# A change to a kernel

A Trainium2 kernel in raw Bass. Each change is traced through the code before it is run; then its result is given, and at the end why.

## The inputs

The reference program's inputs, by name, type and shape:

~~~text
x: float32 [8, 256, 128]
ctx_1024: float32 [8, 256, 128]
L0_attn_W_qkv: float32 [384, 128]
L0_attn_b_qkv: float32 [384]
L0_attn_W_out: float32 [128, 128]
L0_attn_b_out: float32 [128]
L0_xattn_Wq: float32 [128, 128]
L0_xattn_bq: float32 [128]
L0_xattn_Wk: float32 [128, 128]
L0_xattn_bk: float32 [128]
L0_xattn_Wv: float32 [128, 128]
L0_xattn_bv: float32 [128]
L0_ffn_scores: float32 [512, 8]
L0_ffn_expert_weights: float32 [512, 2]
L0_ffn_top_experts: int32 [512, 2]
L0_ffn_w1: float32 [128, 1024]
L0_ffn_w2: float32 [1024, 128]
L1_attn_W_qkv: float32 [384, 128]
L1_attn_b_qkv: float32 [384]
L1_xattn_Wq: float32 [128, 128]
L1_xattn_bq: float32 [128]
L1_xattn_Wk: float32 [128, 128]
L1_xattn_bk: float32 [128]
L1_xattn_Wv: float32 [128, 128]
L1_xattn_bv: float32 [128]
L1_xattn_Wo: float32 [128, 128]
L1_xattn_bo: float32 [128]
L1_ffn_routing_token: float32 [128]
L1_ffn_gamma_l: float32 [128]
L1_ffn_w1_l: float32 [64, 128]
L1_ffn_b1_l: float32 [64]
L1_ffn_w2_l: float32 [128, 64]
L1_ffn_b2_l: float32 [128]
L1_ffn_gamma_h: float32 [128]
L1_ffn_w1_h: float32 [512, 128]
L1_ffn_b1_h: float32 [512]
L1_ffn_w2_h: float32 [128, 512]
L1_ffn_b2_h: float32 [128]
~~~

## The kernel

This version passes the check below. Parts that the changes do not touch are left out, as marked.

~~~python
import concourse.bass as bass
from concourse import mybir
from contextlib import ExitStack
import numpy as np
fp32 = mybir.dt.float32
bf16 = mybir.dt.bfloat16
int32 = mybir.dt.int32
ALU = mybir.AluOpType
ACT = mybir.ActivationFunctionType
AX = mybir.AxisListType
B, S, D = 8, 256, 128
P = 128
NT = S // P
H, DH = 16, 8
HP = H // 2
ROWS = P // 2
MAXROW = ROWS - 2
UW = DH + 1
TERMS = ((0, 0), (0, 1), (0, 2), (1, 0), (1, 1), (2, 0))
STACKED = 16 * 2 * len(TERMS)
G = 4
NG = H // G
EPS = 1e-5
L = 4
FT = 4
NF = 8
NC = 5
KEFF = 144.0
TOPK = 128
JUST_BELOW = -1e-37
NEVER_ABOVE = 3e38
BLOCKS = (25, 24)
LEVEL0 = 62.0
RANKED = 5
TOP = 80.0
LN2 = float(np.log(2.0))
KV_AT = {-2: (15, 15, 15), -1: (1, 4, 7, 10, 13)}
FIRST = (0, 1, B, B + 1, B + 2)
AHEAD = 2
# ... lines 40 to 52 stand in the diff
def build(nc, t):
    ctx = ExitStack()
    with ctx:
        def sb(name, shape, dt=fp32):
            return ctx.enter_context(nc.sbuf_tensor(name + "_sb", shape, dt))
        def ps(name, shape, dt=fp32):
            return ctx.enter_context(nc.psum_tensor(name, shape, dt))
        def sem(name):
            return ctx.enter_context(nc.semaphore(name))
        x_all = sb("x_all", [P, B * NT, D])
        ctxT = sb("ctxT", [P, B * S])
        ident = sb("ident", [P, P])
        ident_bf = sb("ident_bf", [P, P], bf16)
        minus_half = sb("minus_half", [P, FT])
        one_rows = sb("one_rows", [2, S], bf16)
        w_att = sb("w_att", [P, L, 4, D])
        b_qkv = sb("b_qkv", [P, L, 3])
        bv_cols = sb("bv_cols", [P, 2, P])
        b_vo = sb("b_vo", [P, L, 2, D])
        stats = sb("stats", [P, 2, NT, 6])
        mv = sb("mv", [P, 2, NT, 2])
        rstd = sb("rstd", [P, 2, NT])
        xn = sb("xn", [P, 2, NT, D])
        xnT = sb("xnT", [P, 2, S])
        qkf = sb("qkf", [P, 2, 2, S])
        rest = sb("rest", [P, 2, S])
        parts = sb("parts", [P, 2, 2, 3, S], bf16)
        stack = sb("stack", [P, 3, 2, HP, S], bf16)
        def max_rows(s3, a):
            return stack[MAXROW::ROWS, s3, a]
        v_aug = sb("v_aug", [P, 4, NT, H, 32])
        negmax = sb("negmax", [P, 2, NT, H], bf16)
        maxrow = sb("maxrow", [DH, 2, 2, S], bf16)
        probT = sb("probT", [P, 8, NT, S])
        uT = sb("uT", [P, 2, 2, S])
        den_inv = sb("den_inv", [P, H, 2])
        o_tok = sb("o_tok", [P, 2, NT, D])
        oT = sb("oT", [P, 2, S])
# ... lines 91 to 171 left out
        xnT_psum, xnT_ready, qk_psum, qk_ready = sem("xnT_psum"), sem("xnT_ready"), sem("qk_psum"), sem("qk_ready")
        part1_ready, rest_ready, parts_ready = sem("part1_ready"), sem("rest_ready"), sem("parts_ready")
        v_psum, v_ready = sem("v_psum"), sem("v_ready")
        bv_ready, fold_psum, bias_folded = sem("bv_ready"), sem("fold_psum"), sem("bias_folded")
        stacked, first_keys = [sem(f"stacked{i}") for i in range(3)], sem("first_keys")
        s1_psum, max_ready, maxT_psum, maxT_ready = sem("s1_psum"), sem("max_ready"), sem("maxT_psum"), sem("maxT_ready")
        max_in = [[sem(f"max_in{i}{hf}") for hf in range(2)] for i in range(3)]
# ... lines 179 to 189 left out
        f_xnT_psum, f_xnT_ready, f_h_psum, f_h_ready, f_y_psum, f_wsum_ready, f_x = (
            sem("f_xnT_psum"), sem("f_xnT_ready"), sem("f_h_psum"), sem("f_h_ready"), sem("f_y_psum"), sem("f_wsum_ready"), sem("f_x"))
# ... lines 192 to 211 left out
        def layer(n):
            return WORK[n][0]
# ... lines 214 to 217 left out
        def mid(n):
            return sum(IS_MID[:n])
# ... lines 220 to 225 left out
        def v_count(n):
            return sum(l != CROSS for l, b in WORK[:n + 1])
        def in_middle(n):
            return B + AHEAD <= n < MID_END
        def ahead(i, d):
            return [i + d] if in_middle(i + d) else []
# ... lines 232 to 241 left out
        def many(n):
            return n if n < B else B + LAST_AT.index(n)
        def first_bank(c):
            if H * B <= c < H * (B + 1):
                return s1_ps[2] if c % 2 else s1_ps[(mid(FFN_STEP) + 1) % 2]
# ... lines 247 to 254 left out
        def max_bank(n, hf):
            return (peek_bf if n == B else prep_bf)[0:DH, hf if n == B else 0, :]
# ... lines 257 to 262 left out
        def split(eng, m):
            n, u, w = m, m % 2, item(m) % 2
            eng.wait_ge(qk_ready, 2 * item(m) + 2)
            if m >= 1:
                eng.wait_ge(parts_ready, m)
            if m >= 2:
                wait_stacked(eng, m - 2)
            eng.tensor_copy(parts[:, u, :, 0, :], qkf[:, w]).then_inc(part1_ready, 1)
            eng.wait_ge(part1_ready, n + 1)
            eng.tensor_tensor(rest[:, :, :], qkf[:, w], parts[:, u, :, 0, :], ALU.subtract).then_inc(rest_ready, 1)
            eng.tensor_tensor(parts[:, u, :, 1, :], qkf[:, w], parts[:, u, :, 0, :], ALU.subtract).then_inc(rest_ready, 1)
            eng.wait_ge(rest_ready, 2 * n + 2)
            eng.tensor_tensor(parts[:, u, :, 2, :], rest[:, :, :], parts[:, u, :, 1, :], ALU.subtract).then_inc(parts_ready, 1)
            eng.wait_ge(parts_ready, n + 1)
# ... lines 277 to 335 left out
        def _(pool):
# ... lines 337 to 356 left out
            def add_bias(m):
                n = item(m)
                l = layer(n)
# ... lines 360 to 363 left out
            def value_bias(n):
                pool.wait_ge(xn_ready, n + 1)
                x2 = x_all[:, tiles(n), :]
                pool.tensor_tensor(x2, x2, b_vo[:, CAUSAL, 0:1, :].broadcast_to([P, NT, D]), ALU.add).then_inc(value_biased, 1)
# ... lines 368 to 387 left out
                rs, rn, var = z_rstd[:, b, :], rnorm[:, b, :], z_mv[:, b, :, 1]
                pool.tensor_scalar(rs, var, EPS, None, ALU.add).then_inc(rn_step, 1)
                pool.wait_ge(rn_step, 6 * b + 1)
                pool.tensor_tensor(rs, rs, minus_half[:, 0:NT], ALU.pow).then_inc(rn_step, 1)
                pool.wait_ge(rn_step, 6 * b + 2)
                pool.wait_ge(s_raw_ready, NT * (b + 1))
                pool.tensor_tensor(s_tok[:, b, :], s_raw[:, b, :], rs, ALU.mult).then_inc(s_tok_ready, 1)
                pool.tensor_tensor(rn, var, rs, ALU.mult).then_inc(rn_step, 1)
                pool.wait_ge(rn_step, 6 * b + 3)
                pool.tensor_tensor(rn, rn, rs, ALU.mult).then_inc(rn_step, 1)
                pool.wait_ge(rn_step, 6 * b + 4)
                pool.tensor_scalar(rn, rn, float(D), 1e-24, ALU.mult, ALU.max).then_inc(rn_step, 1)
                pool.wait_ge(rn_step, 6 * b + 5)
                pool.tensor_tensor(rn, rn, minus_half[:, 0:NT], ALU.pow).then_inc(rn_step, 1)
                pool.wait_ge(rn_step, 6 * b + 6)
                pool.tensor_tensor(xr_scale[:, b, :], rn, rs, ALU.mult).then_inc(rn_ready, 1)
            def light_bias_(b):
                if b == 0:
                    pool.wait_ge(d_in, 96)
                pool.wait_ge(xr_ready, b + 1)
                x2 = x_all[:, last_tiles(b), :]
                pool.tensor_tensor(x2, x2, d_b2[:, 1:2, :].broadcast_to([P, NT, D]), ALU.add).then_inc(light_bias, 1)
            def xr_last():
                b = B - 1
                pool.wait_ge(rn_ready, B)
                pool.wait_ge(xrT_psum, b - 1)
                for k in range(NT):
                    i = pool.tensor_scalar(xr[:, b % 2, k, :], x_all[:, last_tiles(b).start + k, :], z_mv[:, b, k, 0:1], xr_scale[:, b, k:k + 1],
                                           ALU.subtract, ALU.mult)
                i.then_inc(xr_ready, 1)
            def f_rstd_step():
                pool.wait_ge(f_mv_ready, FT)
                pool.tensor_scalar(f_rstd[:, :], f_mv[:, :, 1], EPS, None, ALU.add).then_inc(f_rstd_ready, 1)
                pool.wait_ge(f_rstd_ready, 1)
                pool.tensor_tensor(f_rstd[:, :], f_rstd[:, :], minus_half[:, :], ALU.pow).then_inc(f_rstd_ready, 1)
            for lo in MANY:
                if lo == B:
# ... lines 425 to 434 stand in the diff
                        rstd_step_(1)
                        clear_stack(1)
                        clear_stack(2)
                        load_first_keys()
                    elif 2 <= n < B or n >= B + AHEAD_C:
                        rstd_step_(item(n))
                    add_bias(n)
                    if lo == B and n >= lo + 5:
                        z_norms(n - lo - 5)
                    if lo == B and n >= lo + 6:
                        light_bias_(n - lo - 6)
                    if n not in FIRST:
                        split(pool, n)
                    if lo == 0 and B // 2 > n - 3 >= 0:
                        v_ctx_bias(2 * (n - 3))
                        v_ctx_bias(2 * (n - 3) + 1)
            for b in range(3, B):
                z_norms(b)
                if b < B - 1:
                    light_bias_(b - 1)
            xr_last()
            light_bias_(B - 2)
            light_bias_(B - 1)
            for b in range(B):
                pool.wait_ge(heavy_copied, b + 1)
                h2 = heavy[:, NT * b:NT * b + NT, :]
                pool.tensor_tensor(h2, h2, d_b2[:, 0:1, :].broadcast_to([P, NT, D]), ALU.add).then_inc(heavy_ready, 1)
        @block.scalar
        def _(act):
            def exps(n, h):
                c = H * n + h
                act.wait_ge(s2_psum, c + 1)
                if c >= 8:
                    act.wait_ge(pv_psum, c // G - 1)
                act.activation(probT[:, c % 8], s2_ps[c % 2][:, :, :], ACT.Exp, scale=DH ** -0.5).then_inc(exp_ready, 1)
            def xnT_copy(n):
                bank = pv_ps[0] if in_middle(n) else prep_ps
                act.wait_ge(xnT_psum, n + 1)
                if n >= 2:
                    if layer(n - 2) == CROSS:
                        act.wait_ge(qk_psum, n - 1)
                    else:
                        act.wait_ge(v_psum, v_count(n - 2))
                act.activation(xnT[:, n % 2, :], bank[:, 0, :], ACT.Copy).then_inc(xnT_ready, 1)
            def qk_copy(n):
                act.wait_ge(qk_psum, n + 1)
                if n >= 2:
                    if IS_MID[n - 2]:
                        act.wait_ge(sc_psum, mid(n - 2) + 1)
                    else:
                        act.wait_ge(parts_ready, many(n - 2) + 1)
                if n == 0:
                    act.wait_ge(w_in, 48)
                for a in range(1 if layer(n) == CROSS else 2):
                    act.activation(qkf[:, n % 2, a, :], prep_ps[:, a, :], ACT.Identity,
                                   bias=b_qkv[:, layer(n), a:a + 1]).then_inc(qk_ready, 2 if layer(n) == CROSS else 1)
# ... lines 491 to 495 left out
            def max_copy(n, hf):
                act.wait_ge(maxT_psum, 2 * n + hf + 1)
                if n >= 2:
                    act.wait_ge(max_in[(n - 2) % 3][hf], 16 * ((n - 2) // 3 + 1))
                act.activation(maxrow[:, n % 2, hf, :], max_bank(n, hf)[:, 0:S], ACT.Copy).then_inc(maxT_ready, 1)
            def place_max(n, hf):
                u, s3 = n % 2, n % 3
                act.wait_ge(maxT_ready, 2 * n + hf + 1)
                act.dma_start(max_rows(s3, 0)[:, HP // 2 * hf:HP // 2 * (hf + 1), :], maxrow[:, u, hf, :]).then_inc(max_in[s3][hf], 16)
# ... lines 505 to 509 left out
            def v_copy(m):
                n = item(m)
                act.wait_ge(v_psum, v_count(n))
# ... lines 513 to 516 left out
                act.activation(v_aug[:, m % 4, :, :, 0:DH].rearrange("p t h d -> p (t h) d"),
                               prep_ps[:, 0, :].rearrange("p (h d) -> p h d", d=DH), ACT.Copy).then_inc(v_ready, 1)
            def v_copy_one(n):
                r = mid(n)
                act.wait_ge(v_psum, v_count(n))
                if r >= 2:
                    act.wait_ge(o1_psum, r - 1)
                act.activation(v_one[:, r % 2].rearrange("p t d -> p (t d)"), pv_ps[1][:, 0, :], ACT.Copy).then_inc(v_ready, 1)
            def v_copy_ahead(m):
                act.wait_ge(v_psum, v_count(item(m)))
                act.wait_ge(pv_psum, NG * (m - 3))
                act.activation(v_aug[:, m % 4, :, :, 0:DH].rearrange("p t h d -> p (t h) d"),
                               pv_ps[1][:, 0, :].rearrange("p (h d) -> p h d", d=DH), ACT.Copy).then_inc(v_ready, 1)
# ... lines 530 to 542 left out
                act.activation(d_hT[:, q % 2, f, :], up_bank(c), ACT.Gelu, bias=d_b1[:, f:f + 1]).then_inc(d_h_ready, 1)
            def oT_copy(n):
                act.wait_ge(oT_psum, n + 1)
                if n >= 2:
                    act.wait_ge(y_psum, n - 1)
                act.activation(oT[:, n % 2, :], out_ps[:, 0:S], ACT.Copy).then_inc(oT_ready, 1)
            def softmax_exps(n):
                r = mid(n)
                act.wait_ge(bias_ready, r + 1)
                if r >= 2:
                    act.wait_ge(probT_psum, r - 1)
                for k in range(NT):
                    w = P if layer(n) == CAUSAL and k == 0 else S
                    act.activation(prob[:, r % 2, k, 0:w], s1_ps[r % 2][:, k, 0:w], ACT.Exp, bias=negbias[:, r % 2, k:k + 1],
                                   scale=D ** -0.5, accum_out=den[:, r % 2, k:k + 1]).then_inc(prob_ready, 1)
            def probT_copy(n):
                r = mid(n)
                w = 3 * P if layer(n) == CAUSAL else 4 * P
                act.wait_ge(probT_psum, r + 1)
                if r >= 2:
                    act.wait_ge(o1_psum, r - 1)
                act.activation(probT1[:, r % 2, 0:w], s2_ps[r % 2][:, :, :].rearrange("p t q -> p (t q)")[:, 0:w],
                               ACT.Copy).then_inc(probT_ready, 1)
            def f_xnT_copy():
                act.wait_ge(f_xnT_psum, 1)
                act.activation(f_xnT[:, :], pv_ps[1][:, :, :].rearrange("p t q -> p (t q)"), ACT.Copy).then_inc(f_xnT_ready, 1)
            def expert_gelus(first, end):
                for f in range(first, end):
                    act.wait_ge(f_h_psum, f + 1)
                    act.activation(f_hT[:, f, :], s2_ps[f % 2][:, :, :].rearrange("p t q -> p (t q)"),
                                   ACT.Gelu_apprx_tanh).then_inc(f_h_ready, 1)
            def load_ctx(part):
                half = slice(part * B * S // 2, (part + 1) * B * S // 2)
                act.dma_start(ctxT[:, half], t["ctxT"][:, half]).then_inc(ctx_in[part], 16)
            act.wait_ge(x_in[0], 16)
            load_ctx(0)
            load_ctx(1)
# ... lines 580 to 585 stand in the diff
                            u_copy(B - 1)
                        if i == FFN_STEP:
                            f_xnT_copy()
# ... lines 589 to 611 stand in the diff
                for i in steps_of(lo):
                    x = prepared(i, lo)
                    for h in range(H):
                        if has(i, lo):
                            exps(i, h)
                        if h == 1 and has(i - 1, lo):
                            u_copy(i - 1)
                        if h == 3 and has(i, lo) and i != B:
                            max_copy(i, 1)
                        if h == 4 and has(i, lo) and i != B:
                            place_max(i, 1)
                        if h == 3 and x is not None:
                            xnT_copy(x)
                        for _ in range(KV_AT.get(i, ()).count(h)):
                            kv_copy(kv_done)
                            kv_done += 1
                        if h == 7 and x is not None:
                            qk_copy(x)
                        if (i, h) == (-3, 7):
                            value_biases()
                        if h == 11 and has(i + 1, lo):
                            max_copy(i + 1, 0)
                        if h == 12 and has(i + 1, lo):
                            place_max(i + 1, 0)
                        if h == 11 and has(i - 1, lo):
                            oT_copy(i - 1)
                        if h == 15 and x is not None and has(i + 3, lo):
                            v_copy(i + 3)
                        if h == 0 and lo == B and has(i - 3, lo):
                            xrT_copy(i - 3 - B)
            def shift_exp(j):
                act.wait_ge(shifted_ready, j + 1)
                act.activation(e_row[:, :], shifted[:, :], ACT.Exp).then_inc(e_ready, 1)
            def branch_copies(q):
                for b in (2 * q, 2 * q + 1):
                    act.wait_ge(d_y_psum, 2 * b + 1)
                    act.activation(heavy[:, NT * b:NT * b + NT, :], heavy_bank(b), ACT.Copy).then_inc(heavy_copied, 1)
# ... lines 649 to 672 left out
        def _(dve):
# ... lines 674 to 679 left out
            def ln_stats(n):
                u, l = n % 2, layer(n)
                if l == 0 and n % 2 == 0:
                    dve.wait_ge(x_in[n // 2], 16)
                if l == CROSS:
                    dve.wait_ge(x_ready, batch(n) + 1)
                if l == CAUSAL:
                    dve.wait_ge(x_mid, mid(place_of(CROSS, batch(n))) + 1)
                    if batch(n) < FT // NT:
                        dve.wait_ge(f_x, FT)
                if l == LAST:
                    dve.wait_ge(x_mid, mid(place_of(CAUSAL, batch(n))) + 1)
                for k in range(NT):
                    dve.bn_stats(stats[:, u, k, :], x_all[:, tiles(n).start + k, :]).then_inc(stats_ready, 1)
                for k in range(NT):
                    dve.wait_ge(stats_ready, NT * n + k + 1)
                    dve.bn_aggr(mv[:, u, k, :], stats[:, u, k, :]).then_inc(mv_ready, 1)
# ... lines 697 to 711 left out
            def row_max(n, h):
                c = H * n + h
                dve.wait_ge(s1_psum, c + 1)
                if h == 0 and n >= 2:
                    dve.wait_ge(maxT_psum, 2 * (n - 1))
# ... lines 717 to 729 left out
            def residual(n):
                dve.wait_ge(y_psum, n + 1)
                dve.wait_ge(biased, n + 1)
                x2 = x_all[:, tiles(item(n)), :]
                dve.tensor_tensor(x2, out_ps[:, 0:S].rearrange("p (t d) -> p t d", d=D), x2, ALU.add).then_inc(x_ready, 1)
            def softmax_bias(n):
                r = mid(n)
                sc = s1_ps[r % 2]
                dve.wait_ge(sc_psum, r + 1)
                if layer(n) == CAUSAL:
                    for k in range(NT):
                        dve.tensor_tensor(sc[:, k, k * P:(k + 1) * P], sc[:, k, k * P:(k + 1) * P], causal[:, :],
                                          ALU.add).then_inc(mask_step, 1)
                    dve.wait_ge(mask_step, NT * sum(l == CAUSAL for l, b in WORK[:n + 1]))
                    dve.tensor_reduce(negbias_raw[:, r % 2, 0:1], sc[:, 0, 0:P], axis=AX.X, op=ALU.max,
                                      negate=True).then_inc(negmax1_ready, 1)
                    dve.tensor_reduce(negbias_raw[:, r % 2, 1:2], sc[:, 1, :], axis=AX.X, op=ALU.max,
                                      negate=True).then_inc(negmax1_ready, 1)
                else:
                    dve.tensor_reduce(negbias_raw[:, r % 2, :], sc[:, :, :], axis=AX.X, op=ALU.max,
                                      negate=True).then_inc(negmax1_ready, 2)
                dve.wait_ge(negmax1_ready, 2 * (r + 1))
                if r >= 2:
                    dve.wait_ge(prob_ready, NT * (r - 1))
                dve.tensor_scalar(negbias[:, r % 2, :], negbias_raw[:, r % 2, :], D ** -0.5, None,
                                  ALU.mult).then_inc(bias_ready, 1)
            def residual_one(n):
# ... lines 757 to 760 left out
                if layer(n) == CAUSAL:
                    dve.wait_ge(value_biased, sum(l == CAUSAL for l, b in WORK[:n + 1]))
# ... lines 763 to 768 left out
            def f_norm_stats():
                dve.wait_ge(x_mid, max(mid(place_of(CROSS, b)) for b in range(FT // NT)) + 1)
# ... lines 771 to 796 left out
                if b == 0:
                    dve.wait_ge(d_in, 96)
                dve.wait_ge(z_mv_ready, NT * (b + 1))
                for k in range(NT):
                    c = NT * b + k
                    if c >= 1:
                        dve.wait_ge(s_raw_ready, c)
                    dve.scalar_tensor_tensor(out=s_junk[:, :], in0=x_all[:, last_tiles(b).start + k, :], scalar=z_mv[:, b, k, 0:1], in1=route[:, :],
                                             op0=ALU.subtract, op1=ALU.mult, accum_out=s_raw[:, b, k:k + 1]).then_inc(s_raw_ready, 1)
            def xr_apply(b):
                dve.wait_ge(rn_ready, b + 1)
                if b >= 2:
                    dve.wait_ge(xrT_psum, b - 1)
                for k in range(NT):
                    i = dve.tensor_scalar(xr[:, b % 2, k, :], x_all[:, last_tiles(b).start + k, :], z_mv[:, b, k, 0:1], xr_scale[:, b, k:k + 1],
                                          ALU.subtract, ALU.mult)
                i.then_inc(xr_ready, 1)
            def ranks(b):
                if b == 0:
                    dve.wait_ge(mask_ready, 2 * NT + 1)
                dve.wait_ge(others_psum, b + 1)
                for k in range(NT):
                    c = NT * b + k
                    if c >= 1:
                        dve.wait_ge(rank_ready, c)
                    dve.scalar_tensor_tensor(out=rank_junk[:, :], in0=s1_ps[2][:, 0, :], scalar=s_tok[:, b, k:k + 1], in1=rank_mask[:, k, :],
                                             op0=ALU.subtract, op1=ALU.is_gt, accum_out=rank[:, k, b:b + 1]).then_inc(rank_ready, 1)
            def fold_gamma():
                dve.wait_ge(d_in, 96)
                dve.tensor_scalar(d_w1[:, 0:NC - 1, :], d_w1[:, 0:NC - 1, :], gamma[:, 0:1], D ** 0.5, ALU.mult, ALU.mult).then_inc(d_folded, 1)
                dve.tensor_scalar(d_w1[:, NC - 1, :], d_w1[:, NC - 1, :], gamma[:, 1:2], D ** 0.5, ALU.mult, ALU.mult).then_inc(d_folded, 1)
                dve.memset(ones[:, :], 1.0).then_inc(s_row_ready, 1)
                dve.memset(k_inv[:, :], 1.0 / KEFF).then_inc(s_row_ready, 1)
                dve.memset(level[:, 0:1], S / KEFF * float(np.exp(LEVEL0))).then_inc(chain, 1)
            for lo in MANY:
                if lo == B:
                    fold_gamma()
# ... lines 834 to 848 stand in the diff
                            for k in range(FT):
# ... lines 850 to 859 stand in the diff
                            f_apply()
                for i in steps_of(lo):
                    x = prepared(i, lo)
                    for h in range(H):
                        ln = x if lo else i + 3
                        if h == at(lo, 0, 1) and ln is not None and ln != 1:
                            ln_stats(ln)
                            if ln == 0:
                                ln_stats(1)
                        if has(i + 1, lo):
# ... lines 870 to 876 stand in the diff
                            if ln == 0:
                                ln_apply(1)
                        if h == 3 and i == -3:
                            prepare_v_aug(slice(2, 4), 2)
                        if h == 4 and has(i - 1, lo):
                            normalise(i - 1)
                        if (i, h) == (-3, 9):
                            split(dve, 0)
                            fold_bias(0)
                        if (i, h) == (-2, 9):
                            split(dve, 1)
                        if (i, h) == (B - 1, 9) and lo == 0:
                            fold_bias(1)
                        if h == 15 and has(i - 1, lo):
                            residual(i - 1)
                        if lo == B and has(i - 2, lo):
                            if h == 3:
                                z_norm_stats(i - 2 - B)
                            if h == 7:
                                z_route(i - 2 - B)
                            if h == 12:
                                xr_apply(i - 2 - B)
                        if i == 2 * B - 1 and h % 3 == 2:
                            ranks(h // 3)
            z_norm_stats(B - 2)
            z_route(B - 2)
            normalise(2 * B - 1)
            ranks(RANKED)
            xr_apply(B - 2)
            residual(2 * B - 1)
            z_norm_stats(B - 1)
            z_route(B - 1)
            ranks(B - 2)
            dve.wait_ge(s_row_psum, 1)
            dve.tensor_copy(s_row[:, :], pv_ps[0][0:B, 0, :]).then_inc(s_row_ready, 1)
            dve.wait_ge(s_row_ready, 3)
            dve.tensor_reduce(shift[:, :], s_row[:, :], axis=AX.X, op=ALU.max).then_inc(s_row_ready, 1)
# ... lines 914 to 983 left out
        def _(pe):
# ... lines 985 to 988 left out
            def xn_transpose(n):
                u = n % 2
                bank = pv_ps[0] if in_middle(n) else prep_ps
                pe.wait_ge(xn_ready, n + 1)
                for k in range(NT):
                    i = pe.transpose(bank[:, 0, k * P:(k + 1) * P], xn[:, u, k, :], ident[:, :])
                i.then_inc(xnT_psum, 1)
            def qk_project(n):
                u, l = n % 2, layer(n)
                pe.wait_ge(xnT_ready, n + 1)
# ... lines 999 to 1019 left out
            def v_project(n):
                u, l = n % 2, layer(n)
# ... lines 1022 to 1030 left out
            def max_transpose(n, hf):
                pe.wait_ge(max_ready, H * n + 8 * hf + 8)
                for k in range(NT):
                    i = pe.transpose(max_bank(n, hf)[:, k * P:(k + 1) * P], negmax[:, n % 2, k, 8 * hf:8 * hf + 8], ident_bf[:, :])
                i.then_inc(maxT_psum, 1)
# ... lines 1036 to 1069 left out
            def weighted_sum(n, g):
                pe.wait_ge(exp_ready, H * n + G * (g + 1))
                if g == 0:
                    pe.wait_ge(v_ready, v_count(item(n)))
# ... lines 1074 to 1083 left out
            def u_transpose(n):
# ... lines 1085 to 1089 left out
                for k in range(NT):
                    for hf in range(2):
                        c = (2 * k + hf) * P
                        i = pe.transpose(out_ps[:, c:c + P], uT[:, n % 2, hf, k * P:(k + 1) * P], ident[:, :])
                i.then_inc(u_psum, 1)
            def o_transpose(n):
                pe.wait_ge(o_ready, n + 1)
                for k in range(NT):
                    i = pe.transpose(out_ps[:, k * P:(k + 1) * P], o_tok[:, n % 2, k, :], ident[:, :])
                i.then_inc(oT_psum, 1)
            def xr_transpose(b):
                pe.wait_ge(xr_ready, b + 1)
                for k in range(NT):
                    i = pe.transpose(prep_ps[:, 0, k * P:(k + 1) * P], xr[:, b % 2, k, :], ident[:, :])
                i.then_inc(xrT_psum, 1)
            def out_project(n):
                pe.wait_ge(oT_ready, n + 1)
                for k in range(NT):
                    i = pe.matmul(out_ps[:, k * D:(k + 1) * D], oT[:, n % 2, k * P:(k + 1) * P], w_att[:, layer(item(n)), 3, :],
                                  start=True, stop=True)
                i.then_inc(y_psum, 1)
            def spread_scores(b):
                pe.wait_ge(s_tok_ready, b + 1)
                if b == 0:
                    pe.wait_ge(max_ready, 2 * H * B)
                if b >= 1:
                    pe.wait_ge(rank_ready, NT * b)
                for k in range(NT):
                    i = pe.transpose(s1_ps[2][:, 0, k * P:(k + 1) * P], s_tok[:, b, k:k + 1].broadcast_to([P, P]), ident[:, :])
                i.then_inc(others_psum, 1)
            def rank_transpose():
                pe.wait_ge(rank_ready, NT * B)
                for k in range(NT):
                    i = pe.transpose(s1_ps[2][0:B, 1, k * P:(k + 1) * P], rank[:, k, :], ident[:, :])
                i.then_inc(rank_psum, 1)
            def up(q, chunks=range(NC)):
                for f in chunks:
                    c = NC * q + f
                    if c >= 2:
                        pe.wait_ge(d_h_ready, c - 1)
                    pe.matmul(up_bank(c), d_w1[:, f, :], xrT[:, 2 * S * q:2 * S * (q + 1)],
                              start=True, stop=True).then_inc(d_h_psum, 1)
# ... lines 1132 to 1137 stand in the diff
                    for h in (2 * j, 2 * j + 1):
                        scores_for_max(B, h, k)
            def scores_one(n):
                r, u = mid(n), n % 2
                pe.wait_ge(qk_ready, 2 * n + 2)
                if r >= 2:
                    pe.wait_ge(prob_ready, NT * (r - 1))
                for k in range(NT):
                    w = P if layer(n) == CAUSAL and k == 0 else S
                    keys = k_ctx[:, S * batch(n):S * batch(n) + S] if layer(n) == CROSS else qkf[:, u, 1, 0:w]
                    i = pe.matmul(s1_ps[r % 2][:, k, 0:w], qkf[:, u, 0, k * P:(k + 1) * P], keys, start=True, stop=True)
                i.then_inc(sc_psum, 1)
            def prob_tiles(n):
                tiles = [(0, 0), (1, 0), (1, 1)] if layer(n) == CAUSAL else [(0, 0), (1, 0), (1, 1), (0, 1)]
                return [(q, k, c * P) for c, (q, k) in enumerate(tiles)]
            def prob_transpose(n):
                r = mid(n)
                pe.wait_ge(prob_ready, NT * (r + 1))
                if r >= 2:
                    pe.wait_ge(probT_ready, r - 1)
                if n == FFN_STEP:
                    pe.wait_ge(f_x, FT)
                bank = s2_ps[r % 2][:, :, :].rearrange("p t q -> p (t q)")
                for q, k, c in prob_tiles(n):
                    i = pe.transpose(bank[:, c:c + P], prob[:, r % 2, q, k * P:(k + 1) * P], ident[:, :])
                i.then_inc(probT_psum, 1)
            def weighted_sum_one(n):
                r = mid(n)
                pe.wait_ge(probT_ready, r + 1)
                if layer(n) == CROSS:
                    pe.wait_ge(v_ctx_ready, batch(n) + 1)
                else:
                    pe.wait_ge(v_ready, v_count(n))
                if r >= 1:
                    pe.wait_ge(x_mid, r)
                for q in range(NT):
                    tiles = sorted((k, c) for q2, k, c in prob_tiles(n) if q2 == q)
                    for k, c in tiles:
                        i = pe.matmul(out_ps[:, q * D:(q + 1) * D], probT1[:, r % 2, c:c + P], v_ctx[:, batch(n), k, :] if layer(n) == CROSS else v_one[:, r % 2, k, :],
                                      start=(k == 0), stop=(k == tiles[-1][0]))
                i.then_inc(o1_psum, 1)
            def expert_transpose():
                pe.wait_ge(f_xn_ready, FT)
                pe.wait_ge(v_ready, v_count(FFN_STEP))
                for k in range(FT):
                    i = pe.transpose(pv_ps[1][:, k // 2, (k % 2) * P:(k % 2 + 1) * P], f_xn[:, k, :], ident[:, :])
                i.then_inc(f_xnT_psum, 1)
            def expert_ready():
                pe.wait_ge(f_in, 48)
                pe.wait_ge(probT_ready, mid(FFN_STEP))
            def expert_up(f):
                if f >= 2:
                    pe.wait_ge(f_h_ready, f - 1)
                pe.matmul(s2_ps[f % 2][:, :, :].rearrange("p t q -> p (t q)"), f_w1[:, f, :], f_xnT[:, :],
                          start=True, stop=True).then_inc(f_h_psum, 1)
            def expert_down(k):
                if k == 0:
                    pe.wait_ge(f_h_ready, NF)
                if k >= 2:
                    pe.wait_ge(f_x, k - 1)
                for f in range(NF):
                    i = pe.matmul(expert_bank(k), f_hT[:, f, k * P:(k + 1) * P], f_w2[:, f, :],
                                  start=(f == 0), stop=(f == NF - 1))
                i.then_inc(f_y_psum, 1)
            for lo in MANY:
                if lo == B:
                    for i in range(B, MID_END):
                        if i == B:
                            weighted_sum(B - 1, 3)
                            pe.wait_ge(max_ready, H * B)
                        if i == FFN_STEP + 1:
                            pe.wait_ge(max_ready, H * (B + 1))
                        if IS_MID[i]:
                            scores_one(i)
                        if i == B:
# ... lines 1213 to 1218 stand in the diff
                            expert_transpose()
# ... lines 1220 to 1231 stand in the diff
                        if i == B + 1:
                            pe.wait_ge(x_ready, B)
                        if i > B and IS_MID[i - 1] and i - 1 != LAST_ITEM:
                            weighted_sum_one(i - 1)
# ... lines 1236 to 1244 stand in the diff
                            for f in range(NF):
                                expert_up(f)
                                if f % 2:
                                    peek_scores(f // 2)
                            for k in range(FT):
                                peek_scores(NF // 2 + k)
                                expert_down(k)
                prep_free = (qk_ready, 2 * MID_END) if lo else None
                kv_done = 0 if lo == 0 else B
                for i in steps_of(lo):
                    x = prepared(i, lo)
                    if i == B:
                        pe.wait_ge(probT_ready, 2 * B - 1)
                        pe.wait_ge(prob_ready, NT * (2 * B - 1))
                        pe.wait_ge(xnT_ready, MID_END)
                        pe.wait_ge(v_ready, v_count(MID_END - 1))
                    if x == B:
                        pe.wait_ge(w_rest_in, 16)
                    for h in range(H):
                        if (i, h) == (0, 0):
                            pe.wait_ge(kv_copied, 2 * B)
                        stay_busy(BUSY.get((i, h), 0))
                        both_scores(i, h, has(i, lo), has(i + 1, lo))
                        if (i, h) == (B, 0):
                            weighted_sum_one(LAST_ITEM)
                        if i == 2 * B - 1 and h % 3 == 2:
                            spread_scores(h // 3)
                        if h == 1 and has(i - 1, lo):
                            weighted_sum(i - 1, 3)
                        if h == 3 and has(i, lo) and i != B:
                            if prep_free:
                                pe.wait_ge(*prep_free)
                            max_transpose(i, 1)
                            prep_free = (maxT_ready, 2 * i + 2)
                        if h == 3 and has(i - 1, lo):
                            u_transpose(i - 1)
                        if h == 4 and x is not None:
                            if prep_free:
                                pe.wait_ge(*prep_free)
                            xn_transpose(x)
                            prep_free = (xnT_ready, x + 1)
# ... lines 1286 to 1298 left out
                        if h == 10 and has(i + 1, lo):
                            if prep_free:
                                pe.wait_ge(*prep_free)
                            max_transpose(i + 1, 0)
# ... lines 1303 to 1306 left out
                        if h == 14 and x is not None and layer(x) != CROSS:
# ... lines 1308 to 1310 left out
                            prep_free = (v_ready, v_count(x))
# ... lines 1312 to 1381 left out
def laid_out(i):
# ... lines 1383 to 1385 left out
    o_order = np.array([[(4 * (2 * hf + ((j & 1) ^ s)) + (j ^ (j & 1) ^ s)) * DH + d for s in range(2) for d in range(DH)]
                        for hf in range(2) for j in range(G)]).reshape(-1)
# ... lines 1388 to 1423 left out
~~~

## The check

Each version is built for the chip and then run in the instruction-level simulator with its race detector on. The run must end, and the outputs must be finite and agree with the reference within bounds. A version can fail by a data race, a semaphore race, a deadlock, NaN or inf, wrong values, a read of memory that it has not written, or a refusal by the build. The simulator fills memory that was never written with NaN and refuses most reads of bytes that still belong to an earlier tile.

## Change 1, to the kernel above

~~~diff
--- before.py
+++ after.py
@@ -40,13 +40,13 @@
 AHEAD_C = 3
 SELF = (0, 2)
 CROSS, CAUSAL, LAST = 1, 2, 3
-MIDDLE = ((CROSS, 2), (CROSS, 0), (CROSS, 1), (CROSS, 3), (CAUSAL, 2), (CROSS, 4), (CROSS, 5), (CAUSAL, 3), (LAST, 2), (CAUSAL, 4),
-          (CROSS, 6), (CROSS, 7), (CAUSAL, 5), (LAST, 3), (CAUSAL, 6), (CAUSAL, 0), (CAUSAL, 7), (CAUSAL, 1), (LAST, 4))
+MIDDLE = ((CROSS, 2), (CROSS, 0), (CROSS, 1), (CROSS, 3), (CROSS, 4), (CAUSAL, 2), (CROSS, 5), (CROSS, 6), (CROSS, 7), (CAUSAL, 3),
+          (LAST, 2), (CAUSAL, 4), (CAUSAL, 5), (CAUSAL, 6), (LAST, 3), (CAUSAL, 7), (CAUSAL, 0), (CAUSAL, 1), (LAST, 4))
 WORK = tuple((0, b) for b in range(B)) + MIDDLE + tuple((LAST, b) for b in (5, 6, 7, 0, 1))
 MID_END = B + len(MIDDLE)
 IS_MID = tuple(l in (CROSS, CAUSAL) for l, b in WORK)
 LAST_AT = tuple(n for n in range(len(WORK)) if WORK[n][0] == LAST)
-FFN_STEP = B + 10
+FFN_STEP = B + 12
 LAST_ITEM = MID_END - 2
 BUSY = {(-3, 0): 10, (-3, 5): 2, (-3, 9): 4, (-2, 0): 2, (-2, 5): 2, (-2, 9): 3, (-1, 4): 3, (-1, 10): 3,
         (0, 1): 1, (0, 2): 1, (0, 3): 1, (0, 4): 2}
@@ -425,10 +425,11 @@
                     mask_of_ranks()
                     for n in range(B, MID_END):
                         rstd_step_(n)
-                        if n == FFN_STEP:
+                        if n == FFN_STEP + 1:
                             f_rstd_step()
-                        if layer(n - 1) == CAUSAL:
-                            value_bias(n - 1)
+                        if layer(n - 2) == CAUSAL:
+                            value_bias(n - 2)
+                    value_bias(LAST_ITEM)
                 for n in range(lo, lo + B):
                     if n == 0:
                         rstd_step_(0)
@@ -580,6 +581,10 @@
             for lo in MANY:
                 if lo == B:
                     for i in range(B, MID_END):
+                        if i == FFN_STEP + 1:
+                            act.wait_ge(maxT_psum, 2 * B + 2)
+                            for hf in range(2):
+                                max_copy(B, hf)
                         if i > B and IS_MID[i - 1]:
                             probT_copy(i - 1)
                         if i == B:
@@ -589,23 +594,19 @@
                         for n in ahead(i, 1):
                             qk_copy(n)
                         if i == B:
-                            xnT_copy(B + 2)
                             oT_copy(B - 1)
                         if IS_MID[i]:
                             softmax_exps(i)
-                        for n in ahead(i, 2):
-                            if i != B:
-                                xnT_copy(n)
-                        if i == FFN_STEP + 1:
-                            act.wait_ge(maxT_psum, 2 * B + 2)
-                            for hf in range(2):
-                                max_copy(B, hf)
-                                place_max(B, hf)
                         for n in ahead(i, 1):
                             if layer(n) == CAUSAL:
                                 v_copy_one(n)
                             elif layer(n) == LAST:
                                 v_copy_ahead(many(n))
+                        for n in ahead(i, 2):
+                            xnT_copy(n)
+                        if i == FFN_STEP + 1:
+                            for hf in range(2):
+                                place_max(B, hf)
                         if i == FFN_STEP:
                             expert_gelus(0, NF)
                 kv_done = 0 if lo == 0 else B
@@ -834,15 +835,17 @@
                     for i in range(B, MID_END):
                         if i == B:
                             normalise(B - 1)
+                        if IS_MID[i]:
+                            softmax_bias(i)
                         for n in ahead(i, 2):
                             if n > B + AHEAD:
                                 ln_apply(n)
-                        if IS_MID[i]:
-                            softmax_bias(i)
+                        if layer(i) == LAST and i != MID_END - 1:
+                            split(dve, many(i))
+                        if i == B:
+                            residual(B - 1)
                         if i > B and IS_MID[i - 1] and i - 1 != LAST_ITEM:
                             residual_one(i - 1)
-                        for n in ahead(i, 3):
-                            ln_stats(n)
                         if i == FFN_STEP:
                             for h in range(H // 2):
                                 row_max(B, h)
@@ -850,10 +853,8 @@
                                 row_max(B, H // 2 + 2 * k)
                                 row_max(B, H // 2 + 2 * k + 1)
                                 f_residual(k)
-                        if layer(i) == LAST and i != MID_END - 1:
-                            split(dve, many(i))
-                        if i == B:
-                            residual(B - 1)
+                        for n in (ahead(i, 3) if i == B else []) + ahead(i, 4):
+                            ln_stats(n)
                         if i == FFN_STEP - 3:
                             f_norm_stats()
                         if i == FFN_STEP - 2:
@@ -870,7 +871,7 @@
                             row_max(i + 1, h)
                         if (i, h) == (B, 0):
                             residual_one(LAST_ITEM)
-                        if (i, h) == (B, 2):
+                        if (i, h) == (B, 6):
                             split(dve, B + 2)
                         if h == 2 and ln is not None and ln != 1:
                             ln_apply(ln)
@@ -1132,6 +1133,7 @@
             def peek_scores(j):
                 if j == 0:
                     wait_stacked(pe, B)
+                    pe.wait_ge(v_ready, v_count(FFN_STEP + 1))
                 else:
                     pe.wait_ge(max_ready, H * B + 2 * j)
                 for k in range(NT):
@@ -1213,6 +1215,9 @@
                             u_transpose(B - 1)
                         if i == B + 1:
                             pe.wait_ge(exp_ready, H * B)
+                        if i == FFN_STEP + 1:
+                            for hf in range(2):
+                                max_transpose(B, hf)
                         if i > B and IS_MID[i - 1]:
                             prob_transpose(i - 1)
                         if i == FFN_STEP:
@@ -1220,12 +1225,6 @@
                         for n in ahead(i, 1):
                             pe.wait_ge(qk_ready, 2 * n)
                             qk_project(n)
-                        if i == FFN_STEP + 1:
-                            for hf in range(2):
-                                max_transpose(B, hf)
-                        for n in ahead(i, 2):
-                            pe.wait_ge(xnT_ready, n)
-                            xn_transpose(n)
                         if i == B:
                             o_transpose(B - 1)
                             out_project(B - 1)
@@ -1236,9 +1235,14 @@
                         for n in ahead(i, 1):
                             if layer(n) != CROSS:
                                 pe.wait_ge(v_ready, v_count(n - 1))
+                                if i == FFN_STEP:
+                                    pe.wait_ge(f_xnT_ready, 1)
                                 if i == FFN_STEP + 1:
                                     pe.wait_ge(maxT_ready, 2 * B + 2)
                                 v_project(n)
+                        for n in ahead(i, 2):
+                            pe.wait_ge(xnT_ready, n)
+                            xn_transpose(n)
                         if i == FFN_STEP:
                             pe.wait_ge(f_xnT_ready, 1)
                             expert_ready()
~~~

### Trace

1. The hunks in order:
   - Constants: MIDDLE is reordered and FFN_STEP goes from 18 to 20.
   - Pool: `f_rstd_step` runs at FFN_STEP+1, `value_bias` lags by two, and `value_bias(LAST_ITEM)` follows the loop.
   - Act: `max_copy(B, hf)` moves to the top of step FFN_STEP+1. `xnT_copy` moves after the v copies and `place_max` goes last.
   - DVE: `softmax_bias` comes first. `split` and `residual(B-1)` come before `residual_one`. `ln_stats` reaches four items ahead, after the FFN block.
   - DVE: `split(dve, B+2)` moves from h=2 to h=6.
   - PE: `peek_scores(0)` gains a `v_ready` wait, and `max_transpose(B)` moves before `prob_transpose`.
   - PE: `xn_transpose` moves after `v_project`, which gains an `f_xnT_ready` wait.

2. Items written out: 8 C2, 9 C0, 10 C1, 11 C3, 12 C4, 13 K2, 14 C5, 15 C6, 16 C7, 17 K3, 18 L2, 19 K4, 20 K5, 21 K6, 22 L3, 23 K7, 24 K0, 25 K1, 26 L4. Here C is CROSS, K is CAUSAL and L is LAST. There are still 19 items: 8 C, 8 K, 3 L. MID_END is 27 and LAST_ITEM is 25, which is K1. LAST_AT starts 18, 22, 26, so `item(8..10)` follow it. `FIRST` is unaffected.

3. Does any `ln_stats(n)` wait on a later instruction of its own queue? It is issued at DVE step n-4, and items 11 and 12 both at step 8. `residual_one(m)` is at step m+1, before `ln_stats` in the step.
   - K2 (13) at step 9 needs C2 (8), done at step 9.
   - L2 (18) at step 14 needs K2 (13), done at step 14.
   - K3 (17) at step 13 needs C3, done at step 12.
   - K4 at 15 needs step 13, K5 at 16 needs step 15, and K6 at 17 needs step 16.
   - L3 (22) at step 18 needs K3 (17), done at step 18.
   - K7 at 19 needs step 17, and L4 (26) at 22 needs step 20.
   - K0 (24) at step 20 waits `f_x` for 4, and all four `f_residual(k)` stand earlier in the step. K1 is at step 21.
   - Items 11 and 12 need x_ready 4 and 5, and `residual(7)` precedes them.

   All these producers are earlier in the queue.

4. Do the two-slot statistics survive four ahead? Item i+4 shares a slot with i+2, and `ln_apply(i+2)` stands earlier in the same DVE step. At step 8, item 12 shares with 10, which is applied in the lo=0 loop because `n > B + AHEAD` excludes it. In `ln_stats(i+4)` each `bn_aggr` waits on `stats_ready` of a `bn_stats` that DVE issues after the apply, so the apply's reads are complete. The pool rewrites `rstd` only after `mv_ready` of i+4, which follows that apply. The body of `ln_apply` is left out.

5. Pool queue. At n=21, `rstd_step_(21)` needs stats issued at DVE step 17. `f_rstd_step` needs `f_mv_ready`, and `f_norm_stats` is also at step 17 (FFN_STEP-3). `f_apply` on DVE at step 18 needs that pool work. Before it the pool passes `value_bias(17)` at n=19, with xn_ready 18 from step 15. No cycle forms.

6. `value_bias(m)` now follows `rstd_step_(m+2)`, whose stats are at DVE step m-2. `residual_one(m)` is at m+1. For m=24 it is at n=26, with stats at step 22 and use at step 25. For m=25 the added last call serves `residual_one(LAST_ITEM)` at (8, 0). Items 23, 24 and 25 get one bias each, so `value_biased` reaches 8, which matches the causal count.

7. DVE splits. `split(8)` at step 18 waits qk_ready 38, from `qk_copy(18)` at Act step 17. Act step 19 runs `qk_copy(20)`, which waits parts_ready 9. `split(9)` at step 22 waits 46, from Act step 21, and `qk_copy(24)` at Act step 23 waits parts_ready 10. `split(10)` at (8, 6) reads `qkf[:, 0]` of item 26. A later copy to that parity waits for parts_ready 11, and pool's `split(11)` also waits 11 before it uses `rest`. The printed DVE work at (8, 2) to (8, 5) does not wait on `split(10)`. The body of `prepared` is left out.

8. Steps 8 and 9. PE ends step 8 with `xn_transpose(10)` and Act ends with `xnT_copy(10)`, so both orders agree. `xnT_copy(10)` waits qk_psum 9. PE step 9 runs `qk_project(10)` with xnT_ready 11, given by Act step 8. `xn_transpose(11)` needs `ln_apply(11)` from DVE step 9, which stands after `softmax_bias(9)`. PE issued `scores_one(9)` first, so nothing blocks.

9. General step i. `v_copy_one(i+1)` waits `o1_psum` r-1, which is at most item i-1. PE issues `weighted_sum_one(i-1)` before `v_project(i+1)`, and its probT comes first in the Act step. `xnT_copy(i+2)` waits for the v or qk matmul of item i, from PE step i-1. The order holds.

10. FFN at step 20. mid(20) = 11, so item 20 uses `s1_ps[1]`. `first_bank` gives `s1_ps[(11+1)%2] = s1_ps[0]` and `s1_ps[2]`. The last reader of `s1_ps[0]` is `softmax_exps(19)`, and `prob_transpose(19)` has waited on prob_ready 22. Item 21 has r=12, also `s1_ps[0]`, and `pe.wait_ge(max_ready, H * (B + 1))` precedes its scores. The parity is right.

11. Item 21 is causal, so `v_project(21)` writes `pv_ps[1]` in the FFN step, where the old order had a CROSS item. `expert_transpose` used that bank just before. The added `pe.wait_ge(f_xnT_ready, 1)` orders it after `f_xnT_copy`, which stands before `qk_copy(21)` on Act. `expert_transpose` itself waits v_ready v_count(20), from Act step 19. The new wait in `peek_scores(0)` holds PE until `v_copy_one(21)` has read the bank. That copy stands before the gelus on Act, so this is not a deadlock.

12. Deadlock among peeks, experts and row maxima? DVE step 20 does `softmax_bias(20)`, `ln_apply(22)`, `residual_one(19)`, then `row_max`. PE issues `weighted_sum_one(19)` and `xn_transpose(22)` before the experts, and Act reaches the gelus after `xnT_copy(22)`. The queues agree. `expert_ready` waits probT_ready 11, given by item 19 with r=10.

13. Step 21. PE runs scores, then `max_transpose(B, 0..1)`, then `prob_transpose(20)`. Act waits maxT_psum 18, runs `max_copy` twice, then `probT_copy(20)`. The same order stands on both. `v_project(22)` waits maxT_ready 18. `place_max` waits on its own copy, and its DMA moved only later.

14. `max_transpose` now precedes the `f_x` wait inside `prob_transpose(20)`. Could it hit the bank that `f_residual(3)` reads? max_ready 144 comes from `row_max(8, 15)`, before `f_residual(3)`, so that wait does not cover it. The definitions of `expert_bank` and `peek_bf` are left out. The printed `f_x` wait sits where PE first reuses `s2_ps`, which suits expert outputs in `s2_ps`. The wait on maxT_ready before `v_project` puts `peek_bf` on the bank of `pv_ps[1]`. On that reading they are apart, but the printed lines do not settle it.

15. Weighing. Every dependency traced follows queue order, and the counts match the new order. The riskiest new access is `v_project(21)` into `pv_ps[1]` between the expert transpose and the peeks. It is closed by `pe.wait_ge(f_xnT_ready, 1)` and the new `v_ready` wait. The residual risk is step 14, a possible PSUM race. The forecast is a pass.

Verdict before the run: it passes the check (chance of passing: 79 in 100).

### Result

The version passed the check.

## Why change 1 passed

A near version deadlocked:

~~~text
DeadlockException: Deadlock detected!
simulate(): machine quiescent with 57 timeline(s) still parked — deadlock:
  core 0 I-1638: parked on SemWait { wait: SyncWait { sync_type: semaphore, id: 182, ant_name: Some("f_h_psum"), wait_mode: sem_ge_imm, wait_value: Some(5), wait_reg: None }, receive_overhead_ns: 8 }
  core 0 I-196: parked on SemWait { wait: SyncWait { sync_type: semaphore, id: 131, ant_name: Some("parts_ready"), wait_mode: sem_ge_imm, wait_value: Some(10), wait_reg: None }, receive_overhead_ns: 0 }
[cut]
~~~

From that version to this one:

~~~diff
--- before.py
+++ after.py
@@ -847,6 +847,4 @@
                         if i > B and IS_MID[i - 1] and i - 1 != LAST_ITEM:
                             residual_one(i - 1)
-                        for n in (ahead(i, 3) if i == B else []) + ahead(i, 4):
-                            ln_stats(n)
                         if i == FFN_STEP:
                             for h in range(H // 2):
@@ -856,4 +854,6 @@
                                 row_max(B, H // 2 + 2 * k + 1)
                                 f_residual(k)
+                        for n in (ahead(i, 3) if i == B else []) + ahead(i, 4):
+                            ln_stats(n)
                         if i == FFN_STEP - 3:
                             f_norm_stats()
~~~

The delicate place is the DVE queue at `FFN_STEP`, now step 20. `ahead(20, 4)` gives item 24, `(CAUSAL, 0)`. Its `ln_stats` reaches `if batch(n) < FT // NT:` and `dve.wait_ge(f_x, FT)`, a wait for 4. The `f_residual(k)` calls that feed `f_x` are on the same in-order queue (their body is left out). The version holds because `for n in (ahead(i, 3) if i == B else []) + ahead(i, 4):` stands after the loop that ends in `f_residual(k)`.

The near version has that loop before the row maxima. DVE then stops at the `f_x` wait and never issues `row_max(B, 0)`. PE issues `expert_up(0)` to `expert_up(3)` and `peek_scores(0)`, then stops in `peek_scores(1)` at `pe.wait_ge(max_ready, H * B + 2 * j)`, a wait for 130. `f_h_psum` stays at 4, so the gelu of f = 4 waits for 5, as the message prints. `split(9)`, the source of the tenth `parts_ready`, stands at DVE step 22 and is never reached. Which instruction I-196 is, the message does not name.

The deciding rule comes from the code, and the skill pages give VectorE strict FIFO: a wait must not precede its only producer on that queue.

On a chip. No chip run of this version is shown, and a pass in the simulator leaves that open.

The trace in hindsight. Step 3 decided it: it put K0 at step 20 and noted that "all four `f_residual(k)` stand earlier in the step", exactly what the near version breaks. Steps 4, 5 and 7 lean on left-out bodies (`ln_apply`, `rstd_step_`, `f_norm_stats`, `prepared`), and the producer of `f_x` is also left out. Step 14 inferred the banks of `expert_bank` and `peek_bf`. The pass settles its doubt for the simulator: no race was reported with `max_transpose` ahead of the `f_x` wait.

To carry over. When a reordered work list and a longer look-ahead move a statistics call to another step, recompute which item it handles in each step, and check that any semaphore it waits on whose only producer is on the same in-order queue is fed by calls placed earlier there.
